# A change to a kernel

A Trainium2 kernel in raw Bass. Each change is traced through the code before it is run; then its result is given, and at the end why.

## The inputs

From the reference program:

~~~python
kernel_name = 'mk_conv_seq_d1_conv_nhwc768_943412'
_drawn_inputs = setup_inputs
def setup_inputs(seed: int = 0):
    np.random.seed(seed)
    _w = jnp.asarray
    def _rec_inputs():
        import jax
        import jax.numpy as jnp
        _gk = jax.random.key(seed)
        x = -4.65e-05 + 0.9999 * jax.random.normal(jax.random.fold_in(_gk, 1), (2, 128, 256, 768), jnp.float32)
        return x
    x = _rec_inputs()
    def _L0_conv_setup():
        import jax, jax.numpy as jnp
        import numpy as np
        DIM = 768
        N_BLOCKS = 8
        BLOCK = DIM // N_BLOCKS
        HIDDEN = BLOCK * 1
        LAMBDA = 0.01
        def _softshrink(x, lam):
            return jnp.sign(x) * jnp.maximum(jnp.abs(x) - lam, 0.0)
        key = jax.random.key(seed)
        ks = jax.random.split(key, 5)
        B, H, W = (2, 128, 256)
        x = jax.random.normal(ks[0], (B, H, W, DIM), dtype=jnp.float32)
        std = 0.02
        w1r = std * jax.random.truncated_normal(ks[1], -2.0, 2.0, (N_BLOCKS, BLOCK, HIDDEN), jnp.float32)
        w1i = std * jax.random.truncated_normal(ks[2], -2.0, 2.0, (N_BLOCKS, BLOCK, HIDDEN), jnp.float32)
        w2r = std * jax.random.truncated_normal(ks[3], -2.0, 2.0, (N_BLOCKS, HIDDEN, BLOCK), jnp.float32)
        w2i = std * jax.random.truncated_normal(ks[4], -2.0, 2.0, (N_BLOCKS, HIDDEN, BLOCK), jnp.float32)
        b1r = jnp.zeros((N_BLOCKS, HIDDEN), jnp.float32)
        b1i = jnp.zeros((N_BLOCKS, HIDDEN), jnp.float32)
        b2r = jnp.zeros((N_BLOCKS, BLOCK), jnp.float32)
        b2i = jnp.zeros((N_BLOCKS, BLOCK), jnp.float32)
        return {'x': x, 'w1r': w1r, 'w1i': w1i, 'b1r': b1r, 'b1i': b1i, 'w2r': w2r, 'w2i': w2i, 'b2r': b2r, 'b2i': b2i}
    _L0_conv_all = _L0_conv_setup()
    _L0_conv_in = {k: v for k, v in _L0_conv_all.items() if k in ('w1r', 'w1i', 'b1r', 'b1i', 'w2r', 'w2i', 'b2r', 'b2i', )}
    del _L0_conv_all
    return {
        "x": x,
        "L0_conv_w1r": _L0_conv_in["w1r"],
        "L0_conv_w1i": _L0_conv_in["w1i"],
        "L0_conv_b1r": _L0_conv_in["b1r"],
        "L0_conv_b1i": _L0_conv_in["b1i"],
        "L0_conv_w2r": _L0_conv_in["w2r"],
        "L0_conv_w2i": _L0_conv_in["w2i"],
        "L0_conv_b2r": _L0_conv_in["b2r"],
        "L0_conv_b2i": _L0_conv_in["b2i"],
    }
def setup_inputs(seed=0):
    import zlib
    import numpy as np
    out = dict(_drawn_inputs(seed))
    spreads = {'L0_conv_b1r': (0.0, 0.522),
     'L0_conv_b1i': (0.0, 0.521),
     'L0_conv_b2r': (0.0, 0.1),
     'L0_conv_b2i': (0.0, 0.1)}
    factors = {}
    for name, (base, spread) in spreads.items():
        noise = np.random.default_rng([zlib.crc32(name.encode()), seed]).standard_normal(out[name].shape)
        drawn = base * np.exp(spread * noise) if base else spread * noise
        out[name] = jnp.asarray(drawn.astype(out[name].dtype))
    for name, factor in factors.items():
        out[name] = (out[name] * factor).astype(out[name].dtype)
    return out
~~~

## The kernel

This version passes the check below.

~~~python
from contextlib import ExitStack
import concourse.bass as bass
import numpy as np
from concourse import mybir
from concourse.alu_op_type import AluOpType as ALU
F32 = mybir.dt.float32
ACT = mybir.ActivationFunctionType
B, H, W, D = 2, 128, 256, 768
NB = 8
C = D // NB
WH = W // 2
K = H // 2 + 1
KM = H - K
NP = WH // 2
T = 2 * NP + 1
UNITS = B * NB
LAMBDA = 0.01
GROUPS = 8
LAG = 4
BIAS = 2
SLOTS = 2
def dft_constants():
    h = np.arange(H)[:, None]
    w = np.arange(WH)[:, None]
    k = np.arange(K)[None, :]
    kw = np.concatenate([2 * np.arange(NP) + 1, 2 * np.arange(NP), [WH]])
    angle = 2 * np.pi * ((w * kw[None, :]) % W) / W
    a = np.stack([np.cos(angle), -np.sin(angle)], axis=2) / np.sqrt(W)
    a[:, -1, 1] = 0.0
    a = a.reshape(WH, 2 * T)
    angle = 2 * np.pi * ((h * k) % H) / H
    s, c = np.sin(angle) / np.sqrt(H), np.cos(angle) / np.sqrt(H)
    s[:, K - 1] = 0.0
    hf = np.concatenate([s, c, -s], axis=1)
    kh = np.concatenate([np.arange(K), -np.arange(1, KM + 1)])[:, None]
    angle = 2 * np.pi * ((kh * h.T) % H) / H
    hi = np.concatenate([np.cos(angle), np.sin(angle)], axis=1) / np.sqrt(H)
    wt = np.arange(WH)[None, :]
    def row(kw, im):
        angle = 2 * np.pi * ((kw * wt) % W) / W
        twice = 1.0 if kw in (0, WH) else 2.0
        return (-np.sin(angle) if im else np.cos(angle)) * twice / np.sqrt(W)
    odd = [row(2 * j + 1, im) for j in range(NP) for im in (0, 1)]
    even = [row(0, 0)] + [row(2 * j, im) for j in range(1, NP) for im in (1, 0)] + [row(WH, 0)]
    wi = np.concatenate([np.concatenate(odd), np.concatenate(even)], axis=1)
    every = np.concatenate([a, hf, hi, wi], axis=1)
    return np.ascontiguousarray(every, dtype=np.float32)
A0, HF0 = 0, 2 * T
HI0 = HF0 + 3 * K
WI0 = HI0 + 2 * H
NCONST = WI0 + 2 * WH
def build(nc, x, w1r, w1i, b1r, b1i, w2r, w2i, b2r, b2i, consts, out):
    xv = x.rearrange("b h (j w) (n c) -> b n w h j c", j=2, c=C)
    ov = out.rearrange("b h (j w) (n c) -> b n w h j c", j=2, c=C)
    with ExitStack() as ctx:
        def sb(name, shape):
            return ctx.enter_context(nc.sbuf_tensor(name, shape, F32))
        def sem(name):
            return ctx.enter_context(nc.semaphore(name))
        X = sb("X", [128, H, 2, C])
        YZ = sb("YZ", [128, 2 * T, C])
        const = sb("const", [128, NCONST])
        w1 = sb("w1", [C, 3, C])
        w2 = sb("w2", [C + 1, 3, C])
        b1 = sb("b1", [C, 2])
        work = sb("work", [128, 2312])
        def piece(at, *shape):
            n = int(np.prod(shape))
            v = work[:, at:at + n]
            names = "abc"[:len(shape)]
            return v.rearrange(f"p ({' '.join(names)}) -> p {' '.join(names)}", **dict(zip(names, shape)))
        Xs = piece(0, SLOTS, 2, H)
        o1 = piece(512, SLOTS, 2, H)
        Yr = piece(1024, SLOTS, 2, C)
        PiS = piece(1408, SLOTS, 2 * K)
        res = piece(1928, SLOTS, 2, C)
        A1 = piece(0, SLOTS, 2, H)
        A2 = piece(512, SLOTS, 2, H)
        fold = piece(1024, SLOTS, 2, H)
        G = piece(1536, SLOTS, 2 * H)
        Os = piece(2048, SLOTS, H)
        psum = [ctx.enter_context(nc.psum_tensor(f"ps{i}", [128, 512], F32)) for i in range(8)]
        P = psum[0:2]
        M1 = psum[2:4]
        M2 = psum[4:6]
        PA = psum[6:8]
        Acol = const[:, A0:A0 + 2 * T]
        SCS = const[:, HF0:HF0 + 3 * K]
        HIc = const[:, HI0:HI0 + H]
        HIs = const[:, HI0 + H:HI0 + 2 * H]
        WIo = const[:, WI0:WI0 + WH]
        WIe = const[:, WI0 + WH:WI0 + 2 * WH]
        def view(start, group, step, n):
            return bass.AP(tensor=YZ[:].tensor, offset=start * C,
                           ap=[[2 * T * C, 128], [group * C, 2], [step * C, n], [1, C]])
        Z_rows = view(0, 2 * NP + 1, 1, H)
        Z_im = view(1, 2 * NP - 1, 2, NP)
        Z_re = view(0, 2 * NP + 3, 2, NP)
        counted = {e: {n: sem(n) for n in names} for e, names in {
            "pe": ("h_done", "mix1_done", "mix2_done", "ih_done", "a_done", "iw_done"),
            "act": ("yr_ready", "pi_ready", "o1_ready", "g_ready", "y_ready", "odd_ready"),
            "dve": ("xs_ready", "clip_ready", "z_ready", "a12_ready", "out_ready"),
            "pool": ("fold_ready", "row_added", "last_added"),
        }.items()}
        (h_done, mix1_done, mix2_done, ih_done, a_done, iw_done) = counted["pe"].values()
        (yr_ready, pi_ready, o1_ready, g_ready, y_ready, odd_ready) = counted["act"].values()
        (xs_ready, clip_ready, z_ready, a12_ready, out_ready) = counted["dve"].values()
        (fold_ready, row_added, last_added) = counted["pool"].values()
        weights_ready = sem("weights_ready")
        pool_waits = sem("pool_waits")
        const_in = sem("const_in")
        weights_in = sem("weights_in")
        x_in = sem("x_in")
        res_in = [sem(f"res_in{i}") for i in range(SLOTS)]
        stored = [sem(f"stored{i}") for i in range(LAG)]
        WEIGHT_DMAS = 8
        def made(n):
            return n + 1 + BIAS
        def freed(n):
            return n - SLOTS + 1 + BIAS
        def x_loads(u):
            return 16 * (2 * GROUPS + H // 2 * (u - 1))
        block = ctx.enter_context(nc.Block())
        @block.sync
        def _(sp):
            def load_weights(n):
                for dst, src in ((w1[:, 0, :], w1r[n]), (w1[:, 1, :], w1i[n]),
                                 (w2[0:C, 1, :], w2r[n]), (w2[0:C, 2, :], w2i[n]),
                                 (b1[:, 0:1], b1r[n].rearrange("(c a) -> c a", a=1)),
                                 (b1[:, 1:2], b1i[n].rearrange("(c a) -> c a", a=1)),
                                 (w2[C:C + 1, 1, :], b2r[n].rearrange("(a c) -> a c", a=1)),
                                 (w2[C:C + 1, 2, :], b2i[n].rearrange("(a c) -> a c", a=1))):
                    sp.dma_start(dst, src).then_inc(weights_in, 16)
            def load_unit(b, n):
                for g in range(GROUPS):
                    rows = slice(g * H // GROUPS, (g + 1) * H // GROUPS)
                    sp.dma_start(X[:, rows], xv[b, n][:, rows]).then_inc(x_in, 16)
            def finish_unit(v, b, n, nxt):
                def turn(i, d, load=True, store=True, replace=True):
                    p = LAG * i + d
                    if load:
                        for r in range(SLOTS):
                            sp.wait_ge(row_added, freed(H * v + 2 * p + r))
                            sp.dma_start(res[:, r], xv[b, n][:, bass.ds(2 * p + r, 1)].rearrange(
                                "w h j c -> w (h j) c")).then_inc(res_in[r], 16)
                    if store:
                        sp.wait_ge(row_added, made(H * v + 2 * p - 1))
                        rows = bass.ds(2 * p - 2, 2)
                        sp.dma_start(ov[b, n][:, rows], X[:, rows]).then_inc(stored[(d - 1) % LAG], 16)
                    if replace:
                        sp.wait_ge(stored[d], 16 * (H // 2 // LAG * v + i))
                        rows = bass.ds(2 * p - 2 * LAG, 2)
                        sp.dma_start(X[:, rows], xv[nxt[0], nxt[1]][:, rows]).then_inc(x_in, 16)
                sp.wait_ge(out_ready, made(C * v + C - 1))
                for d in range(LAG):
                    turn(0, d, store=d > 0, replace=False)
                with sp.Fori(1, H // 2 // LAG) as i:
                    for d in range(LAG):
                        turn(i, d)
                for d in range(LAG):
                    turn(H // 2 // LAG, d, load=False, store=d == 0)
            def next_weights(u, n):
                sp.wait_ge(mix2_done, made(T * u + T - 1))
                load_weights(n)
            sp.dma_start(const[:], consts).then_inc(const_in, 16)
            load_unit(0, 0)
            load_weights(0)
            sp.wait_ge(fold_ready, made(C - 1))
            load_unit(1, 0)
            next_weights(0, 0)
            with sp.Fori(0, NB - 1) as k:
                finish_unit(2 * k, 0, k, (0, k + 1))
                next_weights(2 * k + 1, k + 1)
                finish_unit(2 * k + 1, 1, k, (1, k + 1))
                next_weights(2 * k + 2, k + 1)
            finish_unit(UNITS - 2, 0, NB - 1, (1, NB - 1))
            sp.wait_ge(last_added, made(C - 1))
            for g in range(GROUPS):
                rows = slice(g * H // GROUPS, (g + 1) * H // GROUPS)
                sp.dma_start(ov[1, NB - 1][:, rows], X[:, rows]).then_inc(stored[g % LAG], 16)
            for s in range(LAG):
                sp.wait_ge(stored[s], 16 * (H // 2 // LAG * (UNITS - 1) + GROUPS // LAG))
        @block.tensor
        def _(pe):
            def h_sums(u, t, slot):
                pe.wait_ge(yr_ready, made(T * u + t))
                pe.matmul(P[slot][0:C, 0:2 * K], Yr[:, slot, 0, :], SCS[:, K:3 * K], start=True, stop=True)
                pe.matmul(P[slot][0:C, 2 * K:4 * K], Yr[:, slot, 1, :], SCS[:, 0:2 * K],
                          start=True, stop=True).then_inc(h_done, 1)
            def mix1(u, t, slot):
                pe.wait_ge(xs_ready, made(T * u + t))
                m = M1[slot]
                pe.matmul(m[0:C, 0:H], w1[:, 0, :], Xs[0:C, slot, 0, :], start=True, stop=False)
                pe.matmul(m[0:C, 0:H], w1[:, 2, :], Xs[0:C, slot, 1, :], start=False, stop=True)
                pe.matmul(m[0:C, H:2 * H], w1[:, 1, :], Xs[0:C, slot, 0, :], start=True, stop=False)
                pe.matmul(m[0:C, H:2 * H], w1[:, 0, :], Xs[0:C, slot, 1, :],
                          start=False, stop=True).then_inc(mix1_done, 1)
            def mix2(u, t, slot):
                pe.wait_ge(o1_ready, made(T * u + t))
                m = M2[slot][:, 0:2 * C]
                pe.matmul(m, o1[0:C + 1, slot, 0, :], w2[:, 1:3, :], start=True, stop=False)
                pe.matmul(m, o1[0:C, slot, 1, :], w2[0:C, 0:2, :], start=False, stop=True).then_inc(mix2_done, 1)
            def phase1(u):
                if not (isinstance(u, int) and u == 0):
                    pe.wait_ge(out_ready, made(C * (u - 1) + C - 1))
                h_sums(u, 0, 0)
                h_sums(u, 1, 1)
                pe.wait_ge(weights_ready, u + 1)
                mix1(u, 0, 0)
                def pair(t):
                    for d in range(2):
                        pe.wait_ge(xs_ready, freed(T * u + t + d))
                        h_sums(u, t + d, d)
                        pe.wait_ge(o1_ready, freed(T * u + t + d - 1))
                        mix1(u, t + d - 1, 1 - d)
                        pe.wait_ge(z_ready, freed(T * u + t + d - 2))
                        mix2(u, t + d - 2, d)
                with pe.Fori(0, (NP - 1) // 3) as i:
                    for d in range(3):
                        pair(6 * i + 2 * d + 2)
                pe.wait_ge(xs_ready, freed(T * u + T - 1))
                h_sums(u, T - 1, 0)
                pe.wait_ge(o1_ready, freed(T * u + T - 2))
                mix1(u, T - 2, 1)
                pe.wait_ge(z_ready, freed(T * u + T - 3))
                mix2(u, T - 3, 0)
                pe.wait_ge(o1_ready, freed(T * u + T - 1))
                mix1(u, T - 1, 0)
                pe.wait_ge(z_ready, freed(T * u + T - 2))
                mix2(u, T - 2, 1)
                pe.wait_ge(z_ready, freed(T * u + T - 1))
                mix2(u, T - 1, 0)
            def ih(u, c, slot):
                pe.wait_ge(a12_ready, made(C * u + c))
                pe.wait_ge(g_ready, freed(C * u + c))
                for g in range(2):
                    p = P[slot][:, g * H:(g + 1) * H]
                    pe.matmul(p, A1[:, slot, g, :], HIc, start=True, stop=False)
                    last = pe.matmul(p, A2[:, slot, g, :], HIs, start=False, stop=True)
                last.then_inc(ih_done, 1)
            def a_forward(u, c, slot):
                pe.wait_ge(fold_ready, made(C * u + c))
                pe.wait_ge(y_ready, freed(C * u + c))
                pe.matmul(PA[slot][:, 0:H], fold[:, slot, 0, :], Acol[:, 0:H], start=True, stop=True)
                pe.matmul(PA[slot][:, H:2 * T], fold[:, slot, 1, :], Acol[:, H:2 * T],
                          start=True, stop=True).then_inc(a_done, 1)
            def iw(u, c, slot):
                pe.wait_ge(g_ready, made(C * u + c))
                pe.wait_ge(out_ready, freed(C * u + c))
                pe.matmul(M1[slot][:, 0:H], WIe, G[:, slot, H:2 * H], start=True, stop=True)
                pe.matmul(M1[slot][:, H:2 * H], WIo, G[:, slot, 0:H], start=True, stop=True).then_inc(iw_done, 1)
            def phase2(u, forward):
                def channel(c, slot, first=False):
                    ih(u, c, slot)
                    if forward:
                        a_forward(u + 1, c, slot)
                    if not first:
                        iw(u, c - 1, 1 - slot)
                channel(0, 0, first=True)
                channel(1, 1)
                for c in range(2, 6):
                    channel(c, c % 2)
                with pe.Fori(1, C // 6) as i:
                    for d in range(6):
                        channel(6 * i + d, d % 2)
                iw(u, C - 1, 1)
            for s in counted["pe"].values():
                pe.sem_inc(s, BIAS)
            pe.wait_ge(const_in, 16)
            with pe.Fori(0, C // 4) as i:
                for d in range(4):
                    a_forward(0, 4 * i + d, d % 2)
            phase1(0)
            phase2(0, True)
            with pe.Fori(1, UNITS - 1) as u:
                phase1(u)
                phase2(u, True)
            phase1(UNITS - 1)
            phase2(UNITS - 1, False)
        @block.scalar
        def _(act):
            Y = YZ[:].rearrange("p (k a) c -> p k a c", a=2)
            def copy_pi(u, t, slot):
                act.wait_ge(h_done, made(T * u + t))
                act.activation(PiS[0:C, slot], P[slot][0:C, 2 * K:4 * K], ACT.Copy).then_inc(pi_ready, 1)
            def relu(u, t, slot):
                act.wait_ge(mix1_done, made(T * u + t))
                act.activation(o1[0:C, slot, 0, :], M1[slot][0:C, 0:H], ACT.Relu, bias=b1[:, 0:1])
                act.activation(o1[0:C, slot, 1, :], M1[slot][0:C, H:2 * H], ACT.Relu,
                               bias=b1[:, 1:2]).then_inc(o1_ready, 1)
            def copy_yr(u, t, slot, k):
                act.activation(Yr[:, slot], Y[:, bass.ds(k, 1)].rearrange("p k a c -> p (k a) c"),
                               ACT.Copy).then_inc(yr_ready, 1)
            def phase1(u):
                act.wait_ge(y_ready, made(C * u + C - 1))
                copy_yr(u, 0, 0, 0)
                copy_yr(u, 1, 1, NP)
                copy_pi(u, 0, 0)
                def step(t, d, k):
                    if k is not None:
                        act.wait_ge(h_done, freed(T * u + t + 1))
                        copy_yr(u, t + 1, 1 - d, k)
                    act.wait_ge(xs_ready, freed(T * u + t))
                    copy_pi(u, t, d)
                    act.wait_ge(mix2_done, freed(T * u + t - 1))
                    relu(u, t - 1, 1 - d)
                step(1, 1, 1)
                with act.Fori(0, (NP - 2) // 2) as j:
                    for i in (2 * j + 1, 2 * j + 2):
                        step(2 * i, 0, NP + i)
                        step(2 * i + 1, 1, i + 1)
                step(T - 3, 0, 2 * NP - 1)
                step(T - 2, 1, 2 * NP)
                step(T - 1, 0, None)
                act.wait_ge(mix2_done, freed(T * u + T - 1))
                relu(u, T - 1, 0)
            def copy_y(u, c, slot):
                act.wait_ge(a_done, made(C * u + c))
                act.activation(YZ[:, :, bass.ds(c, 1)], PA[slot][:, 0:2 * T].rearrange("p (n a) -> p n a", a=1),
                               ACT.Copy).then_inc(y_ready, 1)
            def copy_g(u, c, slot):
                act.wait_ge(ih_done, made(C * u + c))
                act.wait_ge(iw_done, freed(C * u + c))
                act.activation(G[:, slot], P[slot][:, 0:2 * H], ACT.Copy).then_inc(g_ready, 1)
            def copy_odd(u, c, slot):
                act.wait_ge(iw_done, made(C * u + c))
                act.wait_ge(out_ready, freed(C * u + c))
                act.activation(Os[:, slot], M1[slot][:, H:2 * H], ACT.Copy).then_inc(odd_ready, 1)
            def phase2(u, forward):
                act.wait_ge(row_added, H * u + BIAS)
                def channel(c, slot, first=False):
                    copy_g(u, c, slot)
                    if forward:
                        act.wait_ge(a12_ready, made(C * u + c))
                        copy_y(u + 1, c, slot)
                    if not first:
                        copy_odd(u, c - 1, 1 - slot)
                channel(0, 0, first=True)
                channel(1, 1)
                for c in range(2, 6):
                    channel(c, c % 2)
                with act.Fori(1, C // 6) as i:
                    for d in range(6):
                        channel(6 * i + d, d % 2)
                copy_odd(u, C - 1, 1)
            for s in counted["act"].values():
                act.sem_inc(s, BIAS)
            copy_y(0, 0, 0)
            copy_y(0, 1, 1)
            with act.Fori(1, C // 2) as i:
                copy_y(0, 2 * i, 0)
                copy_y(0, 2 * i + 1, 1)
            phase1(0)
            phase2(0, True)
            with act.Fori(1, UNITS - 1) as u:
                phase1(u)
                phase2(u, True)
            phase1(UNITS - 1)
            phase2(UNITS - 1, False)
        @block.vector
        def _(dve):
            def combine(u, t, slot):
                dve.wait_ge(pi_ready, made(T * u + t))
                pr, pi, xs = P[slot][0:C, 0:2 * K], PiS[0:C, slot], Xs[0:C, slot]
                dve.tensor_tensor(xs[:, :, 0:K], pr.rearrange("p (a k) -> p a k", a=2),
                                  pi.rearrange("p (a k) -> p a k", a=2), ALU.add)
                dve.tensor_tensor(xs[:, 0, K:H], pr[:, 1:1 + KM], pi[:, 1:1 + KM], ALU.subtract)
                dve.tensor_tensor(xs[:, 1, K:H], pi[:, K + 1:K + 1 + KM], pr[:, K + 1:K + 1 + KM],
                                  ALU.subtract).then_inc(xs_ready, 1)
            def clip(u, t, slot, m, z):
                dve.wait_ge(mix2_done, made(T * u + t))
                dve.tensor_scalar(z, m, LAMBDA, -LAMBDA, ALU.min, ALU.max).then_inc(clip_ready, 1)
            def shrink(u, t, slot, m, z):
                dve.wait_ge(clip_ready, made(T * u + t))
                dve.tensor_tensor(z, m, z, ALU.subtract).then_inc(z_ready, 1)
            def prepare(u):
                dve.wait_ge(weights_in, 16 * WEIGHT_DMAS * (u + 1))
                dve.tensor_scalar(w1[:, 2, :], w1[:, 1, :], -1.0, None, ALU.mult)
                dve.tensor_scalar(w2[0:C, 0, :], w2[0:C, 2, :], -1.0, None, ALU.mult)
                dve.memset(o1[C:C + 1, 0, 0, :], 1.0)
                dve.memset(o1[C:C + 1, 1, 0, :], 1.0).then_inc(weights_ready, 1)
            pairs = YZ[:].rearrange("p (k a) c -> p k a c", a=2)
            z_nyq = pairs[:, 2 * NP]
            mix2_out = [m[:, 0:2 * C].rearrange("p (a c) -> p a c", a=2) for m in M2]
            mix2_out_of = (mix2_out[0], mix2_out[1][:, ::-1])
            def z_of(j, d):
                return pairs[:, bass.ds(d * NP + j, 1)].rearrange("p k a c -> p (k a) c")
            def phase1(u):
                prepare(u)
                combine(u, 0, 0)
                combine(u, 1, 1)
                def step(t, i, d):
                    z = z_of(i - 1, d)
                    dve.wait_ge(mix1_done, freed(T * u + t))
                    combine(u, t, d)
                    clip(u, t - 2, d, mix2_out_of[d], z)
                    shrink(u, t - 2, d, mix2_out_of[d], z)
                with dve.Fori(0, (NP - 1) // 3) as j:
                    for d in range(3):
                        step(6 * j + 2 * d + 2, 3 * j + d + 1, 0)
                        step(6 * j + 2 * d + 3, 3 * j + d + 1, 1)
                step(T - 1, NP, 0)
                z = z_of(NP - 1, 1)
                clip(u, T - 2, 1, mix2_out_of[1], z)
                shrink(u, T - 2, 1, mix2_out_of[1], z)
                m = mix2_out[0]
                clip(u, T - 1, 0, m, z_nyq)
                dve.wait_ge(clip_ready, made(T * u + T - 1))
                dve.tensor_tensor(z_nyq[:, 0], m[:, 0], z_nyq[:, 0], ALU.subtract)
                dve.tensor_tensor(z_nyq[:, 1], z_nyq[:, 1], m[:, 1], ALU.subtract).then_inc(z_ready, 1)
            def gather(u, c, slot):
                def at(v, n):
                    return v[:, :, :, bass.ds(c, 1)].rearrange("p g n a -> p g (n a)")
                dve.tensor_copy(A1[:, slot], at(Z_rows, H))
                a2 = A2[:, slot].rearrange("p g (n a) -> p g n a", a=2)
                dve.tensor_scalar(a2[:, :, :, 0], at(Z_im, NP), -1.0, None, ALU.mult)
                dve.tensor_copy(a2[:, :, :, 1], at(Z_re, NP)).then_inc(a12_ready, 1)
            def write_out(u, c, slot, forward):
                if forward:
                    dve.wait_ge(fold_ready, made(C * (u + 1) + c))
                    place = [X[:, :, j, bass.ds(c, 1)].rearrange("p h a -> p (h a)") for j in (0, 1)]
                else:
                    dve.wait_ge(last_added, freed(c))
                    place = [fold[:, slot, j, :] for j in (0, 1)]
                dve.wait_ge(odd_ready, made(C * u + c))
                even = M1[slot][:, 0:H]
                dve.tensor_tensor(place[0], even, Os[:, slot], ALU.add)
                dve.tensor_tensor(place[1], even, Os[:, slot], ALU.subtract).then_inc(out_ready, 1)
            def phase2(u, forward):
                dve.wait_ge(z_ready, made(T * u + T - 1))
                gather(u, 0, 0)
                gather(u, 1, 1)
                def channel(c, slot):
                    dve.wait_ge(ih_done, freed(C * u + c))
                    gather(u, c, slot)
                    if not (isinstance(c, int) and c < 3):
                        write_out(u, c - 3, 1 - slot, forward)
                for c in range(2, 6):
                    channel(c, c % 2)
                with dve.Fori(1, C // 6) as i:
                    for d in range(6):
                        channel(6 * i + d, d % 2)
                for c in (C - 3, C - 2, C - 1):
                    write_out(u, c, c % 2, forward)
            def fold_first(c, slot):
                dve.wait_ge(a_done, freed(c))
                lo, hi = (X[:, :, j, bass.ds(c, 1)].rearrange("p h a -> p (h a)") for j in (0, 1))
                dve.tensor_tensor(fold[:, slot, 0, :], lo, hi, ALU.subtract)
                dve.tensor_tensor(fold[:, slot, 1, :], lo, hi, ALU.add).then_inc(fold_ready, 1)
            for s in counted["dve"].values():
                dve.sem_inc(s, BIAS)
            dve.wait_ge(x_in, 16 * GROUPS)
            with dve.Fori(0, C // 4) as i:
                for d in range(4):
                    fold_first(4 * i + d, d % 2)
            phase1(0)
            phase2(0, True)
            with dve.Fori(1, UNITS - 1) as u:
                phase1(u)
                phase2(u, True)
            phase1(UNITS - 1)
            phase2(UNITS - 1, False)
        @block.gpsimd
        def _(pool):
            def alone():
                pool.sem_inc(pool_waits, 1)
            def add_rows(v, i):
                for d in range(2):
                    pool.wait_ge(res_in[d], 16 * (NP * v + i + 1))
                    row = X[:, bass.ds(2 * i + d, 1)].rearrange("p h j c -> p (h j) c")
                    pool.tensor_tensor(row, row, res[:, d], ALU.add).then_inc(row_added, 1)
            def add_unit(v):
                with pool.Fori(0, NP // 2) as i:
                    add_rows(v, 2 * i)
                    add_rows(v, 2 * i + 1)
            def fold_channel(u, c, slot):
                pool.wait_ge(a_done, freed(C * u + c))
                lo, hi = (X[:, :, j, bass.ds(c, 1)].rearrange("p h a -> p (h a)") for j in (0, 1))
                pool.tensor_tensor(fold[:, slot, 0, :], lo, hi, ALU.subtract)
                pool.tensor_tensor(fold[:, slot, 1, :], lo, hi, ALU.add).then_inc(fold_ready, 1)
            def fold_unit(u):
                pool.wait_ge(xs_ready, made(T * (u - 1) + T - 1))
                alone()
                pool.wait_ge(x_in, x_loads(u))
                alone()
                with pool.Fori(0, C // 4) as i:
                    for d in range(4):
                        fold_channel(u, 4 * i + d, d % 2)
            def add_last(c, slot):
                pool.wait_ge(out_ready, made(C * (UNITS - 1) + c))
                for j in range(2):
                    xc = X[:, :, j, bass.ds(c, 1)].rearrange("p h a -> p (h a)")
                    last = pool.tensor_tensor(xc, xc, fold[:, slot, j, :], ALU.add)
                last.then_inc(last_added, 1)
            for s in counted["pool"].values():
                pool.sem_inc(s, BIAS)
            fold_unit(1)
            with pool.Fori(1, UNITS - 1) as u:
                add_unit(u - 1)
                fold_unit(u + 1)
            add_unit(UNITS - 2)
            pool.wait_ge(x_in, x_loads(UNITS))
            with pool.Fori(0, C // 4) as i:
                for d in range(4):
                    add_last(4 * i + d, d % 2)
def kernel(x, L0_conv_w1r, L0_conv_w1i, L0_conv_b1r, L0_conv_b1i,
           L0_conv_w2r, L0_conv_w2i, L0_conv_b2r, L0_conv_b2i):
    import concourse.bacc as bacc
    from concourse.bass_utils import run_bass_kernel_spmd
    nc = bacc.Bacc("TRN2", target_bir_lowering=False, num_devices=1)
    arrays = {
        "x": x, "w1r": L0_conv_w1r, "w1i": L0_conv_w1i, "b1r": L0_conv_b1r, "b1i": L0_conv_b1i,
        "w2r": L0_conv_w2r, "w2i": L0_conv_w2i, "b2r": L0_conv_b2r, "b2i": L0_conv_b2i,
        "consts": dft_constants(),
    }
    arrays = {f"in_{k}": np.ascontiguousarray(v) for k, v in arrays.items()}
    args = [nc.dram_tensor(k, v.shape, F32, kind="ExternalInput").ap() for k, v in arrays.items()]
    out = nc.dram_tensor("out", (B, H, W, D), F32, kind="ExternalOutput").ap()
    build(nc, *args, out)
    r = run_bass_kernel_spmd(nc, [arrays], core_ids=[0])
    return r.results[0]["out"]
~~~

## The check

Each version is built for the chip and then run in the instruction-level simulator with its race detector on. The run must end, and the outputs must be finite and agree with the reference within bounds. A version can fail by a data race, a semaphore race, a deadlock, NaN or inf, wrong values, a read of memory that it has not written, or a refusal by the build. The simulator fills memory that was never written with NaN and refuses most reads of bytes that still belong to an earlier tile.

## Change 1, to the kernel above

~~~diff
--- before.py
+++ after.py
@@ -20,21 +20,16 @@
 BIAS = 2
 SLOTS = 2
 def dft_constants():
-    h = np.arange(H)[:, None]
     w = np.arange(WH)[:, None]
-    k = np.arange(K)[None, :]
     kw = np.concatenate([2 * np.arange(NP) + 1, 2 * np.arange(NP), [WH]])
     angle = 2 * np.pi * ((w * kw[None, :]) % W) / W
     a = np.stack([np.cos(angle), -np.sin(angle)], axis=2) / np.sqrt(W)
     a[:, -1, 1] = 0.0
     a = a.reshape(WH, 2 * T)
-    angle = 2 * np.pi * ((h * k) % H) / H
-    s, c = np.sin(angle) / np.sqrt(H), np.cos(angle) / np.sqrt(H)
-    s[:, K - 1] = 0.0
-    hf = np.concatenate([s, c, -s], axis=1)
-    kh = np.concatenate([np.arange(K), -np.arange(1, KM + 1)])[:, None]
-    angle = 2 * np.pi * ((kh * h.T) % H) / H
-    hi = np.concatenate([np.cos(angle), np.sin(angle)], axis=1) / np.sqrt(H)
+    k = np.arange(H)
+    angle = 2 * np.pi * ((k[:, None] * k[None, :]) % H) / H
+    sin, cos = np.sin(angle) / np.sqrt(H), np.cos(angle) / np.sqrt(H)
+    hf = np.concatenate([sin, cos, -sin[:, 0:K]], axis=1)
     wt = np.arange(WH)[None, :]
     def row(kw, im):
         angle = 2 * np.pi * ((kw * wt) % W) / W
@@ -43,11 +38,10 @@
     odd = [row(2 * j + 1, im) for j in range(NP) for im in (0, 1)]
     even = [row(0, 0)] + [row(2 * j, im) for j in range(1, NP) for im in (1, 0)] + [row(WH, 0)]
     wi = np.concatenate([np.concatenate(odd), np.concatenate(even)], axis=1)
-    every = np.concatenate([a, hf, hi, wi], axis=1)
+    every = np.concatenate([a, hf, wi], axis=1)
     return np.ascontiguousarray(every, dtype=np.float32)
 A0, HF0 = 0, 2 * T
-HI0 = HF0 + 3 * K
-WI0 = HI0 + 2 * H
+WI0 = HF0 + 2 * H + K
 NCONST = WI0 + 2 * WH
 def build(nc, x, w1r, w1i, b1r, b1i, w2r, w2i, b2r, b2i, consts, out):
     xv = x.rearrange("b h (j w) (n c) -> b n w h j c", j=2, c=C)
@@ -60,34 +54,36 @@
         X = sb("X", [128, H, 2, C])
         YZ = sb("YZ", [128, 2 * T, C])
         const = sb("const", [128, NCONST])
-        w1 = sb("w1", [C, 3, C])
+        w1 = sb("w1", [C + 1, 3, C])
         w2 = sb("w2", [C + 1, 3, C])
-        b1 = sb("b1", [C, 2])
-        work = sb("work", [128, 2312])
+        work = sb("work", [128, 2436])
         def piece(at, *shape):
             n = int(np.prod(shape))
             v = work[:, at:at + n]
             names = "abc"[:len(shape)]
             return v.rearrange(f"p ({' '.join(names)}) -> p {' '.join(names)}", **dict(zip(names, shape)))
-        Xs = piece(0, SLOTS, 2, H)
-        o1 = piece(512, SLOTS, 2, H)
-        Yr = piece(1024, SLOTS, 2, C)
-        PiS = piece(1408, SLOTS, 2 * K)
-        res = piece(1928, SLOTS, 2, C)
+        Xs = piece(0, SLOTS, 3, H)
+        o1 = piece(768, SLOTS, 2, H)
+        Yr = piece(1280, SLOTS, 2, C)
+        PiS = piece(1664, SLOTS, 2 * K)
+        k1 = piece(1924, H)
+        res = piece(2052, SLOTS, 2, C)
         A1 = piece(0, SLOTS, 2, H)
         A2 = piece(512, SLOTS, 2, H)
-        fold = piece(1024, SLOTS, 2, H)
-        G = piece(1536, SLOTS, 2 * H)
-        Os = piece(2048, SLOTS, H)
+        Os = piece(1024, SLOTS, H)
+        fold = piece(1280, SLOTS, 2, H)
+        G = piece(1792, SLOTS, 2 * H)
         psum = [ctx.enter_context(nc.psum_tensor(f"ps{i}", [128, 512], F32)) for i in range(8)]
         P = psum[0:2]
         M1 = psum[2:4]
         M2 = psum[4:6]
         PA = psum[6:8]
         Acol = const[:, A0:A0 + 2 * T]
-        SCS = const[:, HF0:HF0 + 3 * K]
-        HIc = const[:, HI0:HI0 + H]
-        HIs = const[:, HI0 + H:HI0 + 2 * H]
+        HIs = const[:, HF0:HF0 + H]
+        HIc = const[:, HF0 + H:HF0 + 2 * H]
+        hf = const[:, HF0:HF0 + 2 * H].rearrange("p (a k) -> p a k", a=2)
+        SC = hf[:, :, 0:K]
+        CnS = bass.AP(tensor=const[:].tensor, offset=HF0 + H, ap=[[NCONST, 128], [H, 2], [1, K]])
         WIo = const[:, WI0:WI0 + WH]
         WIe = const[:, WI0 + WH:WI0 + 2 * WH]
         def view(start, group, step, n):
@@ -98,13 +94,13 @@
         Z_re = view(0, 2 * NP + 3, 2, NP)
         counted = {e: {n: sem(n) for n in names} for e, names in {
             "pe": ("h_done", "mix1_done", "mix2_done", "ih_done", "a_done", "iw_done"),
-            "act": ("yr_ready", "pi_ready", "o1_ready", "g_ready", "y_ready", "odd_ready"),
-            "dve": ("xs_ready", "clip_ready", "z_ready", "a12_ready", "out_ready"),
+            "act": ("yr_ready", "pi_ready", "k1_ready", "o1_ready", "g_ready", "y_ready", "odd_ready"),
+            "dve": ("xs_ready", "sum_ready", "hidden_ready", "clip_ready", "z_ready", "a12_ready", "out_ready"),
             "pool": ("fold_ready", "row_added", "last_added"),
         }.items()}
         (h_done, mix1_done, mix2_done, ih_done, a_done, iw_done) = counted["pe"].values()
-        (yr_ready, pi_ready, o1_ready, g_ready, y_ready, odd_ready) = counted["act"].values()
-        (xs_ready, clip_ready, z_ready, a12_ready, out_ready) = counted["dve"].values()
+        (yr_ready, pi_ready, k1_ready, o1_ready, g_ready, y_ready, odd_ready) = counted["act"].values()
+        (xs_ready, sum_ready, hidden_ready, clip_ready, z_ready, a12_ready, out_ready) = counted["dve"].values()
         (fold_ready, row_added, last_added) = counted["pool"].values()
         weights_ready = sem("weights_ready")
         pool_waits = sem("pool_waits")
@@ -124,10 +120,10 @@
         @block.sync
         def _(sp):
             def load_weights(n):
-                for dst, src in ((w1[:, 0, :], w1r[n]), (w1[:, 1, :], w1i[n]),
+                for dst, src in ((w1[0:C, 0, :], w1r[n]), (w1[0:C, 1, :], w1i[n]),
                                  (w2[0:C, 1, :], w2r[n]), (w2[0:C, 2, :], w2i[n]),
-                                 (b1[:, 0:1], b1r[n].rearrange("(c a) -> c a", a=1)),
-                                 (b1[:, 1:2], b1i[n].rearrange("(c a) -> c a", a=1)),
+                                 (w1[C:C + 1, 1, :], b1i[n].rearrange("(a c) -> a c", a=1)),
+                                 (w1[C:C + 1, 2, :], b1r[n].rearrange("(a c) -> a c", a=1)),
                                  (w2[C:C + 1, 1, :], b2r[n].rearrange("(a c) -> a c", a=1)),
                                  (w2[C:C + 1, 2, :], b2i[n].rearrange("(a c) -> a c", a=1))):
                     sp.dma_start(dst, src).then_inc(weights_in, 16)
@@ -184,17 +180,15 @@
         def _(pe):
             def h_sums(u, t, slot):
                 pe.wait_ge(yr_ready, made(T * u + t))
-                pe.matmul(P[slot][0:C, 0:2 * K], Yr[:, slot, 0, :], SCS[:, K:3 * K], start=True, stop=True)
-                pe.matmul(P[slot][0:C, 2 * K:4 * K], Yr[:, slot, 1, :], SCS[:, 0:2 * K],
+                pe.matmul(P[slot][0:C, 0:2 * K], Yr[:, slot, 0, :], CnS, start=True, stop=True)
+                pe.matmul(P[slot][0:C, 2 * K:4 * K], Yr[:, slot, 1, :], SC,
                           start=True, stop=True).then_inc(h_done, 1)
             def mix1(u, t, slot):
-                pe.wait_ge(xs_ready, made(T * u + t))
-                m = M1[slot]
-                pe.matmul(m[0:C, 0:H], w1[:, 0, :], Xs[0:C, slot, 0, :], start=True, stop=False)
-                pe.matmul(m[0:C, 0:H], w1[:, 2, :], Xs[0:C, slot, 1, :], start=False, stop=True)
-                pe.matmul(m[0:C, H:2 * H], w1[:, 1, :], Xs[0:C, slot, 0, :], start=True, stop=False)
-                pe.matmul(m[0:C, H:2 * H], w1[:, 0, :], Xs[0:C, slot, 1, :],
-                          start=False, stop=True).then_inc(mix1_done, 1)
+                m, xs = M1[slot][0:C], Xs[0:C + 1, slot]
+                pe.wait_ge(sum_ready, made(T * u + t))
+                pe.matmul(m[:, H:2 * H], w1[:, 1, :], xs[:, 0, :], start=True, stop=True)
+                pe.matmul(m[:, 2 * H:3 * H], w1[:, 2, :], xs[:, 1, :], start=True, stop=True)
+                pe.matmul(m[:, 0:H], w1[0:C, 0, :], xs[0:C, 2, :], start=True, stop=True).then_inc(mix1_done, 1)
             def mix2(u, t, slot):
                 pe.wait_ge(o1_ready, made(T * u + t))
                 m = M2[slot][:, 0:2 * C]
@@ -211,7 +205,7 @@
                     for d in range(2):
                         pe.wait_ge(xs_ready, freed(T * u + t + d))
                         h_sums(u, t + d, d)
-                        pe.wait_ge(o1_ready, freed(T * u + t + d - 1))
+                        pe.wait_ge(hidden_ready, freed(T * u + t + d - 1))
                         mix1(u, t + d - 1, 1 - d)
                         pe.wait_ge(z_ready, freed(T * u + t + d - 2))
                         mix2(u, t + d - 2, d)
@@ -220,11 +214,11 @@
                         pair(6 * i + 2 * d + 2)
                 pe.wait_ge(xs_ready, freed(T * u + T - 1))
                 h_sums(u, T - 1, 0)
-                pe.wait_ge(o1_ready, freed(T * u + T - 2))
+                pe.wait_ge(hidden_ready, freed(T * u + T - 2))
                 mix1(u, T - 2, 1)
                 pe.wait_ge(z_ready, freed(T * u + T - 3))
                 mix2(u, T - 3, 0)
-                pe.wait_ge(o1_ready, freed(T * u + T - 1))
+                pe.wait_ge(hidden_ready, freed(T * u + T - 1))
                 mix1(u, T - 1, 0)
                 pe.wait_ge(z_ready, freed(T * u + T - 2))
                 mix2(u, T - 2, 1)
@@ -283,11 +277,13 @@
             def copy_pi(u, t, slot):
                 act.wait_ge(h_done, made(T * u + t))
                 act.activation(PiS[0:C, slot], P[slot][0:C, 2 * K:4 * K], ACT.Copy).then_inc(pi_ready, 1)
+            def copy_k1(u, t, slot):
+                act.wait_ge(mix1_done, made(T * u + t))
+                act.wait_ge(hidden_ready, made(T * u + t - 1))
+                act.activation(k1[0:C], M1[slot][0:C, 0:H], ACT.Copy).then_inc(k1_ready, 1)
             def relu(u, t, slot):
-                act.wait_ge(mix1_done, made(T * u + t))
-                act.activation(o1[0:C, slot, 0, :], M1[slot][0:C, 0:H], ACT.Relu, bias=b1[:, 0:1])
-                act.activation(o1[0:C, slot, 1, :], M1[slot][0:C, H:2 * H], ACT.Relu,
-                               bias=b1[:, 1:2]).then_inc(o1_ready, 1)
+                act.wait_ge(hidden_ready, made(T * u + t))
+                act.activation(o1[0:C, slot], o1[0:C, slot], ACT.Relu).then_inc(o1_ready, 1)
             def copy_yr(u, t, slot, k):
                 act.activation(Yr[:, slot], Y[:, bass.ds(k, 1)].rearrange("p k a c -> p (k a) c"),
                                ACT.Copy).then_inc(yr_ready, 1)
@@ -302,7 +298,7 @@
                         copy_yr(u, t + 1, 1 - d, k)
                     act.wait_ge(xs_ready, freed(T * u + t))
                     copy_pi(u, t, d)
-                    act.wait_ge(mix2_done, freed(T * u + t - 1))
+                    copy_k1(u, t - 1, 1 - d)
                     relu(u, t - 1, 1 - d)
                 step(1, 1, 1)
                 with act.Fori(0, (NP - 2) // 2) as j:
@@ -312,7 +308,7 @@
                 step(T - 3, 0, 2 * NP - 1)
                 step(T - 2, 1, 2 * NP)
                 step(T - 1, 0, None)
-                act.wait_ge(mix2_done, freed(T * u + T - 1))
+                copy_k1(u, T - 1, 0)
                 relu(u, T - 1, 0)
             def copy_y(u, c, slot):
                 act.wait_ge(a_done, made(C * u + c))
@@ -362,11 +358,21 @@
             def combine(u, t, slot):
                 dve.wait_ge(pi_ready, made(T * u + t))
                 pr, pi, xs = P[slot][0:C, 0:2 * K], PiS[0:C, slot], Xs[0:C, slot]
-                dve.tensor_tensor(xs[:, :, 0:K], pr.rearrange("p (a k) -> p a k", a=2),
+                dve.tensor_tensor(xs[:, 0:2, 0:K], pr.rearrange("p (a k) -> p a k", a=2),
                                   pi.rearrange("p (a k) -> p a k", a=2), ALU.add)
-                dve.tensor_tensor(xs[:, 0, K:H], pr[:, 1:1 + KM], pi[:, 1:1 + KM], ALU.subtract)
-                dve.tensor_tensor(xs[:, 1, K:H], pi[:, K + 1:K + 1 + KM], pr[:, K + 1:K + 1 + KM],
+                dve.tensor_tensor(xs[:, 0, K:H], pr[:, KM:0:-1], pi[:, KM:0:-1], ALU.subtract)
+                dve.tensor_tensor(xs[:, 1, K:H], pi[:, K + KM:K:-1], pr[:, K + KM:K:-1],
                                   ALU.subtract).then_inc(xs_ready, 1)
+            def add_parts(u, t, slot):
+                dve.wait_ge(xs_ready, made(T * u + t))
+                dve.tensor_tensor(Xs[0:C, slot, 2], Xs[0:C, slot, 0], Xs[0:C, slot, 1],
+                                  ALU.add).then_inc(sum_ready, 1)
+            def hidden(u, t, slot):
+                dve.wait_ge(mix2_done, freed(T * u + t))
+                dve.wait_ge(k1_ready, made(T * u + t))
+                m = M1[slot][0:C]
+                dve.tensor_tensor(o1[0:C, slot, 0], k1[0:C], m[:, 2 * H:3 * H], ALU.subtract)
+                dve.tensor_tensor(o1[0:C, slot, 1], k1[0:C], m[:, H:2 * H], ALU.add).then_inc(hidden_ready, 1)
             def clip(u, t, slot, m, z):
                 dve.wait_ge(mix2_done, made(T * u + t))
                 dve.tensor_scalar(z, m, LAMBDA, -LAMBDA, ALU.min, ALU.max).then_inc(clip_ready, 1)
@@ -375,10 +381,12 @@
                 dve.tensor_tensor(z, m, z, ALU.subtract).then_inc(z_ready, 1)
             def prepare(u):
                 dve.wait_ge(weights_in, 16 * WEIGHT_DMAS * (u + 1))
-                dve.tensor_scalar(w1[:, 2, :], w1[:, 1, :], -1.0, None, ALU.mult)
+                dve.tensor_tensor(w1[0:C, 2, :], w1[0:C, 1, :], w1[0:C, 0, :], ALU.add)
+                dve.tensor_tensor(w1[0:C, 1, :], w1[0:C, 1, :], w1[0:C, 0, :], ALU.subtract)
+                dve.tensor_scalar(w1[C:C + 1, 2, :], w1[C:C + 1, 2, :], -1.0, None, ALU.mult)
                 dve.tensor_scalar(w2[0:C, 0, :], w2[0:C, 2, :], -1.0, None, ALU.mult)
-                dve.memset(o1[C:C + 1, 0, 0, :], 1.0)
-                dve.memset(o1[C:C + 1, 1, 0, :], 1.0).then_inc(weights_ready, 1)
+                dve.memset(Xs[C:C + 1, :, 0:2, :], 1.0)
+                dve.memset(o1[C:C + 1, :, 0, :], 1.0).then_inc(weights_ready, 1)
             pairs = YZ[:].rearrange("p (k a) c -> p k a c", a=2)
             z_nyq = pairs[:, 2 * NP]
             mix2_out = [m[:, 0:2 * C].rearrange("p (a c) -> p a c", a=2) for m in M2]
@@ -387,19 +395,29 @@
                 return pairs[:, bass.ds(d * NP + j, 1)].rearrange("p k a c -> p (k a) c")
             def phase1(u):
                 prepare(u)
-                combine(u, 0, 0)
-                combine(u, 1, 1)
                 def step(t, i, d):
-                    z = z_of(i - 1, d)
+                    late = not (isinstance(t, int) and t < 3)
+                    z = z_of(i - 1 if d else i - 2, 1 - d) if late else None
                     dve.wait_ge(mix1_done, freed(T * u + t))
                     combine(u, t, d)
-                    clip(u, t - 2, d, mix2_out_of[d], z)
-                    shrink(u, t - 2, d, mix2_out_of[d], z)
-                with dve.Fori(0, (NP - 1) // 3) as j:
-                    for d in range(3):
-                        step(6 * j + 2 * d + 2, 3 * j + d + 1, 0)
-                        step(6 * j + 2 * d + 3, 3 * j + d + 1, 1)
+                    if late:
+                        clip(u, t - 3, 1 - d, mix2_out_of[1 - d], z)
+                    add_parts(u, t, d)
+                    if not (isinstance(t, int) and t < 1):
+                        hidden(u, t - 1, 1 - d)
+                    if late:
+                        shrink(u, t - 3, 1 - d, mix2_out_of[1 - d], z)
+                for t in range(4):
+                    step(t, t // 2, t % 2)
+                with dve.Fori(0, (NP - 2) // 2) as j:
+                    for e in range(2):
+                        for d in range(2):
+                            step(4 * j + 2 * e + d + 4, 2 * j + e + 2, d)
                 step(T - 1, NP, 0)
+                z = z_of(NP - 1, 0)
+                clip(u, T - 3, 0, mix2_out_of[0], z)
+                hidden(u, T - 1, 0)
+                shrink(u, T - 3, 0, mix2_out_of[0], z)
                 z = z_of(NP - 1, 1)
                 clip(u, T - 2, 1, mix2_out_of[1], z)
                 shrink(u, T - 2, 1, mix2_out_of[1], z)
~~~

### Trace

1. Hunks in order.
- `dft_constants`: `hf` becomes sin [128,128], cos [128,128], -sin [128,65]; `hi` is gone; WI0 = HF0+2H+K.
- Buffers: `w1` gains partition 96, `b1` is gone, `work` is 2436 wide. `Xs` has three planes, `k1` is new, phase-2 pieces move.
- Views: `SC`, `CnS`, `HIs`, `HIc` are re-cut from the shared tables.
- Semaphores: `k1_ready`, `sum_ready`, `hidden_ready` are added.
- sync: `load_weights` puts b1i and b1r into `w1` row 96.
- tensor: `h_sums` operands change; `mix1` is three single matmuls into M1 columns 0:384 and waits on `sum_ready`. M1 reuse waits on `hidden_ready`.
- scalar: `copy_k1` is added and `relu` works in place on `o1`.
- vector: `combine` reverses the tail; `add_parts` and `hidden` are added, `prepare` changes, and the `phase1` loop lags by three.

2. Space. X 98304, YZ 258*96*4 = 99072, const 835*4 = 3340, w1 and w2 1152 each, work 9744: 212764 bytes. The former sum is 98304+99072+3860+2304+8+9248 = 212796. Rounding each to 32 bytes gives 212800 against 212832. The budget is about 208 KiB. It fits, below the former use.

3. Constants. `hf` width 128+128+65 = 321 = 2H+K, so WI0 = 579 and NCONST = 835. `SC` takes sin and cos, 65 each. `CnS` starts at HF0+H with step H, giving cos and then -sin at HF0+2H, ending at 579. Both are 130 elements, matching `P[...][0:C, 0:2*K]`; a three-dimensional moving operand against a flat output already stood in `mix2`. Is losing `s[:, K - 1] = 0.0` harmful? sin(pi*h) after the modulo is 0 or about 1e-16, so no.

4. Frequency order. Tail position 65+j now takes `pr[:, KM:0:-1]`, index 63-j, frequency -(63-j) = 65+j modulo 128. That is natural order, 63 elements on each side. For the second plane `K + KM:K:-1` is 128..66, also 63. The inverse rows are now natural k, so `HIc`, `HIs` match.

5. The three products. `prepare` makes w1[2] = wi+wr, then w1[1] = wi-wr, with row 96 of plane 2 negated. M1[H:2H] = (wi-wr)xr + b1i; M1[2H:3H] = (wi+wr)xi - b1r; M1[0:H] = wr(xr+xi). `hidden` gives k1-m3 = wr*xr - wi*xi + b1r and k1+m2 = wi*xr + wr*xi + b1i. Both are right. The second instruction overwrites w1[1] after the first read it: the same vector queue in order, a write behind a finished read stream, not a read of fresh data. No instruction in `prepare` reads another's output.

6. Row 96. `Xs[C:C+1, :, 0:2, :]` is set to 1.0 each unit before `weights_ready`, and PE waits for that before `mix1(u,0,0)`. `combine` writes only 0:96, so the ones survive phase 1. w1[96,0] is never written, but the third matmul reads `w1[0:C, 0, :]` and `xs[0:C, 2, :]`. Eight DMAs are still listed, equal to WEIGHT_DMAS. Every partition start is 0 or 96, and K = 97 is legal.

7. Banks. `mix1` ends at column 384 of 512. Each of its three groups is one start=True matmul over its own columns. By the Trainium skill's PSUM page a start clears bits, not data, over the bank, so no sum is lost. ScalarE reads M1 in `copy_k1` and VectorE in `hidden` after `k1_ready`: disjoint in time. `mix1(t+2)` waits for `hidden(t)`.

8. Overlaps, phase 1: Xs 0:768, o1 768:1280, Yr 1280:1664, PiS 1664:1924, k1 1924:2052, res 2052:2436. Phase 2: A1 0:512, A2 512:1024, Os 1024:1280, fold 1280:1792, G 1792:2304.
- fold over Yr and PiS: Pool waits `xs_ready` for T-1, after the last reads of both. Yr returns only after `y_ready` for C-1.
- G over k1, PiS, res: `copy_g` needs `ih_done`, hence `a12_ready`, after all vector work of phase 1. `row_added` at H*u+2 closes res, and new res loads wait for the last `out_ready`, after the last `iw`.
- Os over o1 slot 1: `copy_odd` needs `iw_done`, after every `mix2`. The next memset of 1024:1152 comes after `write_out` waited for `odd_ready`.
- A1/A2 over Xs and o1 slot 0: `gather` follows the clip that waited for `mix2_done` of T-1. The memset of Xs follows `odd_ready` for C-1, behind the last `ih`.

9. Vector trips. Steps 0..3, then 31 trips covering t = 4..127, then 128. At t=3 (i=1,d=1), clip 0 goes to z_of(0,0). At t=4 (i=2,d=0), clip 1 to z_of(0,1). At t=128, i=64, clip 125 to z_of(62,1). The tail does 126 to z_of(63,0), 127 to z_of(63,1), 128 to z_nyq. Each result is produced once, with the right M2 slot.

10. Removed wait. `relu` no longer waits on `mix2_done`; does `hidden` overwrite an o1 slot still read? It waits `mix2_done` freed(t), meaning mix2(t-2), which also implies relu(t-2). `k1` is single, and `copy_k1(t)` waits for hidden(t-1). `add_parts` waits on `xs_ready`, which supplies the semaphore needed for a same-engine read of fresh data.

11. Cycle at trip s? PE: h(s), mix1(s-1) needing sum(s-1) and hidden(s-3), mix2(s-2) needing z(s-4) and o1(s-2). ScalarE: yr(s+1), pi(s), k1(s-1), relu(s-1). VectorE: xs(s), clip(s-3) needing mix2(s-3) of PE trip s-1, sum(s), hidden(s-1), z(s-3). Everything PE trip s needs comes from vector or scalar trip s-1, which needs PE trip s-1 or less. relu(s-1) needs hidden(s-1), which needs pi(s) and k1(s-1), both issued before it on ScalarE.
Start: k1(0) needs hidden made(-1) = 2, the bias. Relu(0) needs hidden(0) in vector step 1, which needs pi(1), issued before k1(0).

12. End: mix2(126) needs z(124), from step 127. mix1(128) follows with hidden(126). Vector clips 126 after mix2(126), then hidden(128) with k1(128), then z(126). PE's mix2(127) needs z(125), from step 128, and mix2(128) needs z(126). Every new count advances T per unit. No cycle.

13. Nothing found breaks. The riskiest new access is `hidden` writing `o1` while `mix2` may be reading it, closed by `dve.wait_ge(mix2_done, freed(T * u + t))`. Remaining doubt is the in-place w1 arithmetic and acceptance of the reversed slices. A pass is expected.

Verdict before the run: it passes the check (chance of passing: 89 in 100).

### Result

The version failed with a data race.

~~~text
RaceCondition: Single-core race (core 0)
WRITE(work) without proper synchronization with prior op READ(work) which is DVE instruction #1709, but this WRITE is only synchronized with DVE instructions through #1707.
Prior Instruction I-3969 : DVE TensorTensor out=[dt.float32@X_set+190:[[24576, 128], [192, 128]]] in=[dt.float32@ps2_set:[[512, 128], [1, 128]], dt.float32@work_set+1024:[[2436, 128], [1, 128]]] op=AluOpType.subtract  update:S[out_ready]++1
Current Instruction I-3989 : DVE Memset out=[dt.float32@work_set+234624:[[2436, 1], [256, 2], [1, 128]]] mode=Const constant=1065353216  update:S[weights_ready]++1
~~~

## Trying a fix

The prior READ belongs to `write_out`: `X_set+190` is j=1, c=94, and `work_set+1024` is `Os` slot 0. The current WRITE starts at 96*2436+768, so it is `dve.memset(o1[C:C + 1, :, 0, :], 1.0)` on columns 768:896 and 1024:1152. Counting 192 fold, 6 `prepare`, 1033 phase-1, 288 gather and 192 output instructions gives unit 0 a total of 1711, so #1709 is c=94 and the memset is in unit 1. Its ordering reaches #1707 because `odd_ready` for c=95 follows `out_ready` for c=93. Moving `Os` from 2048 to 1024 put it over `o1`; step 8's `odd_ready` argument covers ScalarE's write, not VectorE's last reads. A repair needs completion of channel C-1 before `prepare` writes. A wait there covers both memsets and keeps the layout.

~~~diff
--- before.py
+++ after.py
@@ -381,4 +381,5 @@
                 dve.tensor_tensor(z, m, z, ALU.subtract).then_inc(z_ready, 1)
             def prepare(u):
+                dve.wait_ge(out_ready, made(C * (u - 1) + C - 1))
                 dve.wait_ge(weights_in, 16 * WEIGHT_DMAS * (u + 1))
                 dve.tensor_tensor(w1[0:C, 2, :], w1[0:C, 1, :], w1[0:C, 0, :], ALU.add)
~~~

The wait orders `prepare` after the final `write_out`, including #1709 and the reads of `Os` slot 1. For unit 0 the count is 2, already supplied by `BIAS`; for later units VectorE made all counted increments before waiting, and later ones follow the wait, so no cycle or semaphore race is expected. Space is unchanged. The remaining risk is a second overlap or a value error first exposed in unit 1; the recount of the moved buffers found none. Chance of passing: 88 in 100.

The patched version passed the check.

The run confirms that the added wait removes the reported race and that no second fault shows in this check; the patched version was not run on a chip. It cures the fault with completion order for every `write_out` of the unit before. The whole of change 1 stays. The wait stands at the head of `prepare`, so it also holds the `w1` and `w2` arithmetic, giving up any overlap of those instructions with the last `write_out`. The run did not test a later place. The try's sentence "A repair needs completion of channel C-1 before `prepare` writes" asks for more than the reported race does. The memset writes 1024:1152, which is `Os` slot 0, last read for c = 94; c = 95 reads slot 1, at 1152:1280. By these bytes, completion of channel C-2 before the `o1` memset would order the reported pair, and the `Xs` memset touches no bytes of `Os`. That narrower wait was not run either.

## Why change 1 failed

The deciding rule comes from the message: being later in VectorE's own queue did not count as order between `write_out`'s read and the overwrite in `prepare`, so a semaphore path had to vouch for the read. It is not shown to hold for every overwrite on one engine, since the `w1[0:C, 1, :]` pair of step 5 passes without a wait between.

Before the change, `Os` at 2048:2304 lay over `res` and the memset's columns, 512:640 and 768:896, lay over `A2`. PE reads `A2`, and the `odd_ready` chain, which runs through `iw_done` behind the last `ih`, covered that reader.

Likely only the checker objects. The Trainium skill's TensorE page calls VectorE strict FIFO, and the c = 95 pair and several `prepare` instructions stand between read and overwrite. The hazard measured on its VectorE page is a stale read after a write. No chip run shows it. If so, the added wait serves the check and mends nothing that a chip would get wrong.

The trace in hindsight. Step 8 went wrong: "The next memset of 1024:1152 comes after `write_out` waited for `odd_ready`." The sentence is true by queue order, but as proof of safety it falls short: the wait orders ScalarE's write of `Os`, and not VectorE's own last reads of it. The chain behind `act.wait_ge(out_ready, freed(C * u + c))` should have been followed to the channel it vouches for; it reaches c = 93 and vouches for neither c = 94 nor c = 95. Of these two only c = 94 reads bytes that the memset writes.

Step 5 used similar reasoning, "a write behind a finished read stream", for `w1[0:C, 1, :]`. The patched version keeps those two instructions with no wait between them and passes, so the check accepts that pair. It did not accept the one in step 8, and one accepted pair is no proof for another.

The space sum, frequency order, algebra and loop counts hold on recount.

To carry over. When a change re-packs overlaid scratch buffers, list every reader of the old bytes, the overwriting engine's own included, and compute which of its instructions the last wait actually vouches for under this race detector.
